# A change to a kernel

A Trainium2 kernel in Tile for eight cores. Each change is traced through the code before it is run; then its result is given, and at the end why.

## The inputs

From the reference program:

~~~python
kernel_name = 'mk_adj_preln_d2_adj_256_86b661'
~~~

The reference program's inputs, by name, type and shape, before any split over the cores:

~~~text
x: bfloat16 [3327, 256]
adj: bfloat16 [3327, 3327]
L0_gnn_weight: bfloat16 [256, 256]
L0_gnn_weight_u: bfloat16 [4, 64, 1]
L0_gnn_weight_v: bfloat16 [4, 64, 1]
L0_gnn_bias: bfloat16 [1, 256]
L0_gnn_proj_w: bfloat16 [256, 256]
L0_gnn_proj_b: bfloat16 [256]
L1_gnn_W1: bfloat16 [64, 256]
L1_gnn_W2: bfloat16 [64, 64]
L1_gnn_W3: bfloat16 [64, 256]
L1_gnn_U1: bfloat16 [2, 256, 256]
L1_gnn_U2: bfloat16 [2, 256, 256]
L1_gnn_ln_g: bfloat16 [256]
L1_gnn_ln_b: bfloat16 [256]
~~~

## The kernel

This version passes the check below. Parts that the changes do not touch are left out, as marked.

~~~python
import math
import concourse.bass as bass
import concourse.tile as tile
from concourse import mybir
from concourse.masks import make_identity
BF = mybir.dt.bfloat16
F32 = mybir.dt.float32
A = mybir.AluOpType
AF = mybir.ActivationFunctionType
AX = mybir.AxisListType
N = 3327
NP = 3328
OWN = 416
D = 256
GRP = [list(range(8))]
NEV = 6
CW = 208
PRE = 12
EARLY = 2
BOTH = 22
LATE = 8
LEAD = 10
W0, W1, W2 = 18, 4, 1
FMAX = 30.0
DVE_EVAC = (7, 9, 11)
SKEW = 2
NB = (7, 7, 6, 6)
GB = (0, 7, 14, 20)
VLO = 0.3
VHI = (1.02 * N) ** 0.5
def input_shard_spec():
    return {}
def rows(it):
    return 128 if it < 3 else 32
def cols(it):
    return slice(it * 128, it * 128 + rows(it))
def kernel(tc, ins, outs):
    nc = tc.nc
    v, s, g, pe, sp = nc.vector, nc.scalar, nc.gpsimd, nc.tensor, nc.sync
# ... lines 40 to 45 left out
    with (
        tc.tile_pool(name="const", bufs=1) as cp,
        tc.tile_pool(name="work", bufs=2) as wp,
        tc.tile_pool(name="ps", bufs=1, space=bass.MemoryType.PSUM) as pp,
    ):
        def big(name):
            return pp.tile([128, 2, 512], F32, name=name, tag="big", bufs=2)
        def tp(name):
            return pp.tile([128, 1024], BF, name=name, tag="tp", bufs=4)
        x_sb = cp.tile([128, 4, D], BF, name="x_sb")
        adjRs = [cp.tile([128, NP], BF, name="adjR%d" % a, tag="P%d" % a, bufs=1) for a in range(3)]
        adjS = cp.tile([32, NP], BF, name="adjS", tag="smallbuf", bufs=1)
        adjT = cp.tile([128, 26, OWN], BF, name="adjT")
        sp.dma_start(out=x_sb[:, 0:3, :], in_=ins["x"][bass.ds(off, 384), :].rearrange("(a p) d -> p a d", p=128))
        sp.dma_start(out=x_sb[0:32, 3, :], in_=ins["x"][bass.ds(off + 384, 32), :])
        W = cp.tile([128, 2, D + 4], BF, name="W")
        s.dma_start(out=W[:, :, 0:D], in_=ins["L0_gnn_weight"][:, :].rearrange("(c p) d -> p c d", p=128))
        uvb = cp.tile([128, 2, D], BF, name="uvb")
# ... lines 64 to 68 left out
        sp.dma_start(out=adjS[:, 0:2912], in_=ins["adj"][bass.ds(off + 384, 32), 0:2912])
        sp.dma_start(out=adjS[:, 2913:NP], in_=ins["adj"][bass.ds(off + 384, 32), 2912:N])
# ... lines 71 to 73 left out
        ident = cp.tile([128, 128], BF, name="ident")
        make_identity(nc, ident[:])
        ones1 = cp.tile([1, 128], BF, name="ones1")
        v.memset(ones1[:], 1.0)
        mone = cp.tile([128, 1], F32, name="mone")
        v.memset(mone[:], -1.0)
        bblk = cp.tile([128, 128], F32, name="bblk")
# ... lines 81 to 84 left out
        identf = cp.tile([128, 128], F32, name="identf")
        v.tensor_copy(identf[:], ident[:])
        onef = cp.tile([1, 1], F32, name="onef")
        v.memset(onef[:], 1.0)
        mhalf = cp.tile([128, 4], F32, name="mhalf")
        v.memset(mhalf[:], -0.5)
        phalf = cp.tile([128, 4], F32, name="phalf")
        v.memset(phalf[:], 0.5)
        w123 = cp.tile([64, D + D + 64], BF, name="w123")
        sp.dma_start(out=w123[:, 0:D], in_=ins["L1_gnn_W1"][:, :])
        sp.dma_start(out=w123[:, D:2 * D], in_=ins["L1_gnn_W3"][:, :])
        sp.dma_start(out=w123[:, 2 * D:], in_=ins["L1_gnn_W2"][:, :])
        brow = cp.tile([1, 2, D], BF, name="brow")
        sp.dma_start(out=brow[:, 0, :], in_=ins["L0_gnn_bias"][:, :])
        sp.dma_start(out=brow[:, 1, :], in_=ins["L0_gnn_proj_b"][:].unsqueeze(0))
        lnb = cp.tile([128, 2, D], BF, name="lnb")
        sp.dma_start(out=lnb[:, 0, :], in_=ins["L1_gnn_ln_g"][:].partition_broadcast(128))
        sp.dma_start(out=lnb[:, 1, :], in_=ins["L1_gnn_ln_b"][:].partition_broadcast(128))
        wst = cp.tile([128, 5, 2, D], BF, name="wst", tag="wst")
        sp.dma_start(out=wst[:, 0], in_=ins["L0_gnn_proj_w"][:, :].rearrange("(c p) d -> p c d", p=128))
# ... lines 105 to 107 left out
        def layernorm(src, dst, nm, func):
            mv = wp.tile([128, 4, 2], F32, name="mv" + nm, tag="mv")
            rs = wp.tile([128, 4, 2], F32, name="rs" + nm, tag="rs")
            v.memset(mv[:], 1.0)
            for it in range(4):
                r = rows(it)
                st = wp.tile([128, 6], F32, name="st" + nm, tag="st", bufs=4)
# ... lines 115 to 122 left out
        def transpose_rows(src, nm):
            ps = tp("tp" + nm)
            pv = ps[:, 0:832].rearrange("p (c n) -> p c n", c=2)
            for it in range(4):
                r = rows(it)
                for c in range(2):
                    pe.transpose(pv[:, c, cols(it)], src[:r, it, c * 128:c * 128 + 128], ident[:r, :r])
            dst = cp.tile([128, 2, OWN], BF, name="T" + nm)
            s.copy(dst[:], pv)
            return dst
        kall = cp.tile([128, NP], BF, name="kall")
        qTs = {n: cp.tile([128, OWN], BF, name="qT" + n) for n in "ab"}
        h0 = cp.tile([128, 4, D], BF, name="h0")
        layernorm(x_sb, h0, "a", AF.Relu)
        zf = cp.tile([128, 512], BF, name="zf")
        v.memset(zf[:], 0.0)
        def keep_warm(n):
            ps = tp("warm").bitcast(F32)
            for _ in range(n):
                pe.matmul(ps[:, 0:512], lhsT=ident[:], rhs=zf[:], start=True, stop=True)
        keep_warm(W0)
        h0T = transpose_rows(h0, "h0")
        wtmp = cp.tile([128, 2, 2, D], BF, name="wtmp", tag="adjX")
        wuv = cp.tile([128, 2, 2, 4], F32, name="wuv")
# ... lines 147 to 150 left out
        wvB = cp.tile([128, 2, 4, 128], BF, name="wvB")
        v.tensor_copy(wvB[:], wuv[:, 1].unsqueeze(3).broadcast_to([128, 2, 4, 128]))
        pay1 = cp.tile([128, 4, 268], BF, name="pay1")
        adjX = cp.tile([128, 4, 2, 128], BF, name="adjX", tag="adjX")
        rbc = cp.tile([128, 4, OWN], BF, name="rbc", tag="x2")
        g1 = cp.tile([128, 26, 268], BF, name="g1", tag="gA")
        wall = cp.tile([128, 26, 4], F32, name="wall")
        base = cp.tile([128, 4, D], F32, name="base")
        wT = cp.tile([128, 5, 2, D], BF, name="wT")
        wqk = cp.tile([128, 2, 2, 64], BF, name="wqk")
        w2t = cp.tile([64, 64], BF, name="w2t")
        def gather(parts, dst, src, F, cc, sem):
            i1 = cc.remote_dma_broadcast_einops(
                dst[:, 0:24, :].rearrange("p (r a) f -> p r a f", r=8), src[:, 0:3, :],
                remote_sem=sem, repeat="R p a f -> S p R a f")
            i2 = cc.remote_dma_broadcast_einops(
                dst[:, 24:26, :], src[0:32, 3, :], remote_sem=sem,
                repeat="R (u p) f -> S (R p) u f", sizes={"u": 2, "p": 16})
            return i1 + i2
        def support(it):
            r = rows(it)
            ps = big("sup%d" % it)
            for c in range(2):
                pe.matmul(ps[:r, 0, 0:D + 4], lhsT=h0T[:, c, cols(it)], rhs=W[:, c, :], start=(c == 0), stop=(c == 1))
            up = wp.tile([128, 4], F32, name="up%d" % it, tag="up", bufs=4)
            s.activation(up[:r], ps[:r, 0, D:D + 4], AF.Exp, scale=0.2)
            wf = wp.tile([128, 4], F32, name="wf%d" % it, tag="wf", bufs=4)
            s.activation(wf[:r], ps[:r, 0, D:D + 4], AF.Exp, scale=0.8)
            v.tensor_copy(pay1[:r, it, 260:264], wf[:r])
            v.tensor_tensor(pay1[:r, it, 264:268], wf[:r], pay1[:r, it, 260:264], op=A.subtract)
            pv = pay1[:r, it, 0:260].rearrange("p (h o) -> p h o", h=4)
            v.tensor_tensor(pv[:, :, 0:64], ps[:r, 0, 0:D].rearrange("p (h o) -> p h o", h=4),
                            up[:r].unsqueeze(2).broadcast_to([r, 4, 64]), op=A.mult)
            v.tensor_copy(pv[:, :, 64:65], up[:r].unsqueeze(2))
        def rowfac(h):
            ps = tp("f2_%d" % h).bitcast(F32)
            for c in range(2):
                pe.matmul(ps[:, 0:OWN], lhsT=wvB[:, c, h, :], rhs=h0T[:, c, :], start=(c == 0), stop=(c == 1))
            s.activation(rbc[:, h, :], ps[:, 0:OWN], AF.Exp, scale=0.8)
        def adj_blocks(jp):
            ps = tp("tj")
            pv = ps[:, 0:832].rearrange("p (b n) -> p b n", b=2)
            for b in range(2):
                jt = 2 * jp + b
                for it in range(4):
                    r = rows(it)
                    S = adjRs[it] if it < 3 else adjS
                    st = (jt // 3) * OWN + (jt % 3) * 128
                    pe.transpose(pv[:, b, cols(it)], S[:, st:st + 128] if jt < 24 else adjX[:r, it, jt - 24, :], ident[:r, :r])
            if jp in DVE_EVAC:
                v.tensor_copy(adjT[:, 2 * jp:2 * jp + 2, :], pv)
            else:
                s.copy(adjT[:, 2 * jp:2 * jp + 2, :], pv)
        def weight(m):
            ps = tp("wt%d" % m)
            for ci in range(2):
                for co in range(2):
                    pe.transpose(ps[:, ci * 256 + co * 128:ci * 256 + co * 128 + 128], wst[:, m, co, ci * 128:ci * 128 + 128], ident[:])
            s.copy(wT[:, m], ps[:, 0:512].rearrange("p (c d) -> p c d", c=2))
        def weight_qk():
            ps = tp("w3t")
            for c in range(2):
                pe.transpose(ps[:, c * 64:c * 64 + 64], w123[:, D + c * 128:D + c * 128 + 128], ident[:64, :64])
            pe.transpose(ps[:64, 128:192], w123[:, 2 * D:], ident[:64, :64])
            s.copy(wqk[:, 1], ps[:, 0:128].rearrange("p (c e) -> p c e", c=2))
            s.copy(w2t[:], ps[:64, 128:192])
            ps = tp("wq").bitcast(F32)
            for c in range(2):
                pe.matmul(ps[:, c * 64:c * 64 + 64], lhsT=w123[:, c * 128:c * 128 + 128], rhs=w2t[:], start=True, stop=True)
            s.copy(wqk[:, 0], ps[:, 0:128].rearrange("p (c e) -> p c e", c=2))
        def residual(it):
            r = rows(it)
            ps = tp("pj%d" % it).bitcast(F32)
            for c in range(2):
                pe.matmul(ps[:r, 0:D], lhsT=h0T[:, c, cols(it)], rhs=wT[:, 0, c, :], start=(c == 0), stop=False)
            for c in range(2):
                pe.matmul(ps[:r, 0:D], lhsT=ones1[:, 0:r], rhs=brow[:, c, :], start=False, stop=(c == 1))
            v.tensor_tensor(base[:r, it, :], ps[:r, 0:D], x_sb[:r, it, :], op=A.add)
        def acc(it):
            return accs[it // 2][:rows(it), it % 2, :]
        EF = {}
        def gat_weights(jt):
            nA = 1 if jt % 4 == 3 else 2
            E = wp.tile([128, 1664], BF, name="E", tag="ee", bufs=6)[:, 0:1248].rearrange("p (h n) -> p h n", h=3)
            F = wp.tile([128, OWN], BF, name="F", tag="F", bufs=4)
            EF[jt] = nA, E, F
            for h in range(4 - nA):
                v.tensor_scalar(E[:, h, :], rbc[:, h, :], wall[:, jt, h:h + 1], 1.0, op0=A.mult, op1=A.max)
            for h in range(4 - nA, 4):
                s.activation(F[:] if h == 3 else E[:, h, :], rbc[:, h, :], AF.Relu, bias=mone[:, 0:1], scale=wall[:, jt, h:h + 1])
        def gat_mask(jt):
            nA, E, F = EF[jt]
            v.tensor_tensor(E, E, adjT[:, jt, :].unsqueeze(1).broadcast_to([128, 3, OWN]), op=A.mult)
            g.tensor_tensor(F[:], F[:], adjT[:, jt, :], op=A.mult)
        def gat_sum(jt):
            nA, E, F = EF[jt]
            for it in range(4):
                c0 = (4 - nA) * 65
                pe.matmul(acc(it)[:, c0:260], lhsT=adjT[:, jt, cols(it)], rhs=g1[:, jt, c0:260],
                          start=(jt == 0), stop=False, skip_group_check=True)
                for h in range(4):
                    src = E[:, h, cols(it)] if h < 3 else F[:, cols(it)]
                    pe.matmul(acc(it)[:, h * 65:h * 65 + 65], lhsT=src, rhs=g1[:, jt, h * 65:h * 65 + 65],
                              start=False, stop=(jt == 25), skip_group_check=True)
        for it in range(4):
            r = rows(it)
            S = adjRs[it] if it < 3 else adjS
            for u in range(2):
                last = g.tensor_copy(adjX[:r, it, u, :].rearrange("p (r l) -> p r l", r=8),
                              S[:, :].rearrange("p (r l) -> p r l", r=8)[:, :, 384 + 16 * u:400 + 16 * u])
        chk = cp.tile([128, 12], F32, name="chk")
        f2c = cp.tile([128, 4, 4], F32, name="f2c")
        v.memset(chk[:], 0.0)
        v.memset(f2c[:], 0.0)
        def binary(i, src):
            n = src.free_size()
            o = wp.tile([128, 1664], BF, name="o", tag="ee", bufs=6)[:, 0:n]
            if len(src.shape) == 3:
                o = o.rearrange("p (a b) -> p a b", a=src.shape[1])
            v.scalar_tensor_tensor(o, src, 0.0, src, op0=A.not_equal, op1=A.not_equal, accum_out=chk[:, i:i + 1])
        def own_f2():
            ps = tp("f2c").bitcast(F32)[:, 0:16].rearrange("p (i h) -> p i h", i=4)
            for it in range(4):
                for c in range(2):
                    pe.matmul(ps[:rows(it), it, :], lhsT=h0T[:, c, cols(it)], rhs=wvB[:, c, :, 0], start=(c == 0), stop=(c == 1))
            s.copy(f2c[:, 0:3], ps[:, 0:3])
            s.copy(f2c[0:32, 3], ps[0:32, 3])
        def verdict():
            whi = g1[:, :, 260:264]
            def sum_up():
                ps = tp("vd").bitcast(F32)
                pe.matmul(ps[0:1, 0:1], lhsT=chk[:, 11:12], rhs=bone[:], start=True, stop=True)
                v.tensor_scalar(flag[:], ps[0:1, 0:1], 0.0, None, op0=A.is_gt)
            return [lambda: v.tensor_reduce(chk[:, 7:8], whi, axis=AX.XY, op=A.max),
                    lambda: v.tensor_reduce(chk[:, 8:9], whi, axis=AX.XY, op=A.min, negate=True),
                    lambda: v.tensor_reduce(chk[:, 9:10], f2c[:], axis=AX.XY, op=A.max),
                    lambda: v.tensor_reduce(chk[:, 10:11], f2c[:], axis=AX.XY, op=A.min, negate=True),
                    lambda: v.tensor_tensor(chk[:, 7:11], chk[:, 7:11], lim[:], op=A.is_gt),
                    lambda: v.tensor_reduce(chk[:, 11:12], chk[:, 0:11], axis=AX.X, op=A.add),
                    sum_up]
        flag = cp.tile([1, 1], mybir.dt.int32, name="flag")
        lim = cp.tile([128, 4], F32, name="lim")
        for i, x in enumerate((math.exp(0.8 * FMAX), -math.exp(-0.8 * FMAX), FMAX, FMAX)):
            v.memset(lim[:, i:i + 1], x)
        bone = cp.tile([128, 1], F32, name="bone")
# ... lines 296 to 302 left out
        ET = mybir.EngineType
        with tc.manual_schedule(engines={ET.PE, ET.DVE, ET.Activation}):
            def binary_half(i):
                binary(i, adjRs[i // 2][:, i % 2 * 1664:i % 2 * 1664 + 1664])
            binary_half(0)
            binary_half(1)
# ... lines 309 to 312 left out
            binary_half(2)
            with tc.collective(replica_groups=GRP, shared_outs=[g1[:]], sems=1) as cc:
                inc = gather(None, g1, pay1, 268, cc, cc.sems[0])
                cc.wait_inc(cc.sems[0], inc, acquire=[g1[:]])
            for jp in range(3):
                adj_blocks(jp)
            for h in range(4):
                rowfac(h)
            own_f2()
            for jp in range(3, LEAD):
                adj_blocks(jp)
                if jp < 6:
                    binary_half(jp)
            v.tensor_tensor(wall[:], g1[:, :, 260:264], g1[:, :, 264:268], op=A.add)
            accs = [big("acc0"), big("acc1")]
            units = [(adj_blocks, jp) for jp in range(LEAD, 13)] + [(weight, m) for m in range(5)] + [(residual, i) for i in range(4)]
            units += [(binary, 6, adjT[:, :, 384:416])] + [(f,) for f in verdict()]
            gat_weights(0)
            for jt in range(26 + SKEW):
                if jt < 25:
                    gat_weights(jt + 1)
                if jt < 26:
                    gat_mask(jt)
                if units and jt > 0:
                    f = units.pop(0)
                    f[0](*f[1:])
                if jt >= SKEW:
                    gat_sum(jt - SKEW)
            weight_qk()
        x1 = cp.tile([128, 4, D], F32, name="x1")
        h2 = cp.tile([128, 4, 258], BF, name="h2")
        v.memset(h2[:, :, 256:258], 1.0)
        for it in range(4):
            r = rows(it)
            av = acc(it)[:, 0:260].rearrange("p (h o) -> p h o", h=4)
            rec = wp.tile([128, 4], F32, name="rec", tag="rec", bufs=4)
            v.tensor_scalar(rec[:r], av[:, :, 64:65].rearrange("p h o -> p (h o)"), 1e-30, None, op0=A.max)
            v.reciprocal(rec[:r], rec[:r])
            xv = x1[:r, it, :].rearrange("p (h o) -> p h o", h=4)
            v.tensor_tensor(xv, av[:, :, 0:64], rec[:r].unsqueeze(2).broadcast_to([r, 4, 64]), op=A.mult)
        def masked_softmax_gat():
            hT = cp.tile([128, 26, OWN], BF, name="hT", tag="AT", bufs=1)[:].rearrange("p a b -> p (a b)")
            hTa = hT[:, 0:2 * NP].rearrange("p (c n) -> p c n", c=2)
            e = hT[:, 2 * NP:3 * NP]
            F1 = cp.tile([128, NP], F32, name="F1", tag="gx")
            wuB = wp.tile([128, 2, 4, 128], BF, name="wuB", tag="ee", bufs=6)
            v.tensor_copy(wuB[:], wuv[:, 0].unsqueeze(3).broadcast_to([128, 2, 4, 128]))
            st6 = wp.tile([128, 8], F32, name="st6", tag="st6", bufs=1)
            xt = wp.tile([128, D], BF, name="xt", tag="ee", bufs=6)
            hb = wp.tile([128, D], BF, name="hb", tag="ee", bufs=6)
            for k in range(26):
                if k == 22:
                    sp.dma_start(out=xt[0:96, :], in_=ins["x"][2816:2912, :])
                    sp.dma_start(out=xt[96:128, :], in_=ins["x"][2911:2943, :])
                else:
                    st = k * 128 - (k > 22)
                    sp.dma_start(out=xt[:], in_=ins["x"][st:st + 128, :])
                v.bn_stats(st6[:, 0:6], xt[:])
                v.bn_aggr(st6[:, 6:8], st6[:, 0:6])
                v.tensor_scalar(st6[:, 7:8], st6[:, 7:8], 1e-5, None, op0=A.add)
                g.tensor_tensor(st6[:, 0:1], st6[:, 7:8], mhalf[:, 0:1], op=A.pow)
                v.scalar_tensor_tensor(st6[:, 1:2], st6[:, 6:7], -1.0, st6[:, 0:1], op0=A.mult, op1=A.mult)
                s.activation(hb[:], xt[:], AF.Relu, bias=st6[:, 1:2], scale=st6[:, 0:1])
                ps = tp("fh")
                for c in range(2):
                    pe.transpose(ps[:, c * 128:c * 128 + 128], hb[:, c * 128:c * 128 + 128], ident[:])
                s.copy(hTa[:, :, k * 128:k * 128 + 128], ps[:, 0:256].rearrange("p (c n) -> p c n", c=2))
                ps = tp("fs").bitcast(F32)
                for c in range(2):
                    pe.matmul(ps[:, 0:D], lhsT=hTa[:, c, k * 128:k * 128 + 128], rhs=W[:, c, 0:D], start=(c == 0), stop=(c == 1))
                s.copy(g1[:, k, 0:D], ps[:, 0:D])
            fm = wp.tile([128, 16], F32, name="fm", tag="fm", bufs=1)
            for h in range(4):
                for ch in range(8):
                    ps = tp("ff").bitcast(F32)
                    for c in range(2):
                        pe.matmul(ps[:, 0:OWN], lhsT=wuB[:, c, h, :], rhs=hTa[:, c, ch * OWN:ch * OWN + OWN], start=(c == 0), stop=(c == 1))
                    s.copy(F1[:, ch * OWN:ch * OWN + OWN], ps[:, 0:OWN])
                for it in range(4):
                    r = rows(it)
                    S = adjRs[it] if it < 3 else adjS
                    def scores(ch):
                        c = slice(ch * 832, ch * 832 + 832)
                        l1 = wp.tile([128, 832], F32, name="l1", tag="ee", bufs=6)
                        l2 = wp.tile([128, 832], F32, name="l2", tag="ee", bufs=6)
                        v.tensor_scalar(l1[:r], F1[:r, c], f2c[:r, it, h:h + 1], None, op0=A.add)
                        v.scalar_tensor_tensor(l1[:r], l1[:r], 0.2, l1[:r], op0=A.mult, op1=A.max)
                        v.tensor_tensor(l1[:r], l1[:r], S[:r, c], op=A.mult)
                        v.tensor_scalar(l2[:r], S[:r, c], 0.0, -1e30, op0=A.is_equal, op1=A.mult)
                        v.tensor_tensor(l1[:r], l1[:r], l2[:r], op=A.add)
                        return l1
                    for ch in range(4):
                        v.tensor_reduce(fm[:r, ch:ch + 1], scores(ch)[:r], axis=AX.X, op=A.max)
                    v.tensor_reduce(fm[:r, 4:5], fm[:r, 0:4], axis=AX.X, op=A.max)
                    v.tensor_scalar(fm[:r, 5:6], fm[:r, 4:5], -1e29, fm[:r, 4:5], op0=A.is_gt, op1=A.mult)
                    v.tensor_scalar(fm[:r, 5:6], fm[:r, 5:6], -1.0, None, op0=A.mult)
                    for ch in range(4):
                        s.activation(e[:r, ch * 832:ch * 832 + 832], scores(ch)[:r], AF.Exp, bias=fm[:r, 5:6], accum_out=fm[:r, 8 + ch:9 + ch])
                    v.tensor_reduce(fm[:r, 6:7], fm[:r, 8:12], axis=AX.X, op=A.add)
                    v.tensor_scalar(fm[:r, 6:7], fm[:r, 6:7], 1e-30, None, op0=A.max)
                    v.reciprocal(fm[:r, 7:8], fm[:r, 6:7])
                    ac = tp("fa").bitcast(F32)
                    for k in range(26):
                        ps = tp("fe")
                        pe.transpose(ps[:, 0:r], e[:r, k * 128:k * 128 + 128], ident[:r, :r])
                        eT = wp.tile([128, 128], BF, name="eT", tag="ee", bufs=6)
                        s.copy(eT[:, 0:r], ps[:, 0:r])
                        pe.matmul(ac[:r, 0:64], lhsT=eT[:, 0:r], rhs=g1[:, k, h * 64:h * 64 + 64], start=(k == 0), stop=(k == 25))
                    v.tensor_scalar(x1[:r, it, h * 64:h * 64 + 64], ac[:r, 0:64], fm[:r, 7:8], None, op0=A.mult)
        unsafe = nc.values_load(flag[0:1, 0:1], min_val=0, max_val=1,
                                skip_runtime_bounds_check_because="flag is the 0/1 result of a comparison")
        with tc.If(unsafe > 0, preferred_fallthrough_block=False):
            masked_softmax_gat()
        def turn(src, dst, it, copy):
            r = rows(it)
            ps = tp("tn")
            pv = ps[:, 0:2 * r].rearrange("p (c n) -> p c n", c=2)
            for c in range(2):
                pe.transpose(pv[:, c, :], src[:r, it, c * 128:c * 128 + 128], ident[:r, :r])
            copy(dst[:, :, cols(it)], pv)
        def project(k, XT, dst, it, copy):
            ps = tp("pr").bitcast(F32)
            for c in range(2):
                pe.matmul(ps[:64, 0:rows(it)], lhsT=wqk[:, k, c, :], rhs=XT[:, c, cols(it)], start=(c == 0), stop=(c == 1))
            copy(dst[0:64, cols(it)], ps[:64, 0:rows(it)])
        h2T = cp.tile([128, 2, OWN], BF, name="h2T")
        kTs = {n: cp.tile([64, OWN], BF, name="kT" + n) for n in "ab"}
        mvb = wp.tile([128, 4, 2], F32, name="mvb", tag="mv")
        rsb = wp.tile([128, 4, 2], F32, name="rsb", tag="rs")
        v.memset(mvb[:], 1.0)
        for pr in ((0, 1), (2, 3)):
            for it in pr:
                r = rows(it)
                st = wp.tile([128, 6], F32, name="stb", tag="st", bufs=4)
                v.tensor_tensor(x1[:r, it, :], x1[:r, it, :], base[:r, it, :], op=A.add)
                v.bn_stats(st[:r], x1[:r, it, :])
                v.bn_aggr(mvb[:r, it, :], st[:r])
            sl = slice(pr[0], pr[1] + 1)
            v.tensor_scalar(rsb[:, sl, 1], mvb[:, sl, 1], 1e-5, None, op0=A.add)
            g.tensor_tensor(rsb[:, sl, 0], rsb[:, sl, 1], mhalf[:, sl], op=A.pow)
            v.scalar_tensor_tensor(rsb[:, sl, 1], mvb[:, sl, 0], -1.0, rsb[:, sl, 0], op0=A.mult, op1=A.mult)
            for it in pr:
                r = rows(it)
                s.activation(h2[:r, it, 0:D], x1[:r, it, :], AF.Relu, bias=rsb[:r, it, 1:2], scale=rsb[:r, it, 0:1])
                turn(h2, h2T, it, s.copy)
                project(1, h2T, kTs["a"], it, v.tensor_copy)
        for it in range(4):
            project(0, h2T, qTs["a"], it, v.tensor_copy)
        onesb = cp.tile([128, 128], BF, name="onesb")
        g.memset(onesb[:], 1.0)
        nident = cp.tile([128, 128], BF, name="nident")
        v.tensor_scalar(nident[:], ident[:], -1.0, None, op0=A.mult)
        HF = NP // 2
        HA = 1872
        def search(Ps, Z, fill, share, ahead):
            def t2(nm, w=2):
                return wp.tile([128, w], F32, name=nm, tag=nm)
            I32 = mybir.dt.int32
            junk = wp.tile([128, 896], BF, name="junk", tag="junk", bufs=1)
            tl = wp.tile([128, 4], F32, name="tl", tag="tl")
            G = []
            for gi, its in enumerate(((1, 3), (0, 2))):
# ... lines 475 to 479 left out
                for nm in ("LO", "NW0", "NW1", "HI"):
                    c[nm] = wp.tile([128, 2, 2], F32, name=nm + str(gi), tag=nm + str(gi), bufs=1)
                c["tt"] = t2("tt%d" % gi)
                v.tensor_scalar(c["tt"][:], zz, 1.0 / N, None, op0=A.mult)
                g.tensor_tensor(c["rt"][:], c["tt"][:], phalf[:, 0:2], op=A.pow)
                v.tensor_scalar(c["T"][:], zz, 0.9, None, op0=A.mult)
                v.tensor_copy(c["Tp"][:], c["T"][:])
                v.tensor_tensor(c["ZT"][:], zz, c["T"][:], op=A.subtract)
                v.tensor_copy(c["LO"][:, 1, :], c["ZT"][:])
                v.tensor_scalar(c["HI"][:, 1, :], c["T"][:], -1.0, None, op0=A.mult)
                v.tensor_scalar(c["LO"][:, 0, :], c["rt"][:], VLO, None, op0=A.mult)
                v.tensor_scalar(c["HI"][:, 0, :], c["rt"][:], VHI, None, op0=A.mult)
                v.tensor_copy(c["NW0"][:, 0, :], c["rt"][:])
                c["hi"] = c["HI"]
                G.append(c)
            for k in range(NEV):
                for gi, c in enumerate(G):
# ... lines 497 to 500 left out
                    d = wp.tile([128, 2, 2], F32, name="d", tag="d%d" % gi)
                    p0 = Ps[its[0]]
                    split = k > 0 or gi
                    if split:
                        g.tensor_scalar(nt[:, 0:1], tt[:, 0:1], -1.0, None, op0=A.mult)
                        junk2 = wp.tile([128, HA], BF, name="junk2", tag="junk2", bufs=1)
                        s.activation(junk2[:], p0[:, 0:HA], AF.Sign, bias=nt[:, 0:1], accum_out=sg[:, 0:1])
                        s.activation(junk2[:], p0[:, 0:HA], AF.Relu, bias=nt[:, 0:1], accum_out=sg[:, 1:2])
                        g.tensor_scalar(nt[:, 1:2], sg[:, 0:1], float(HA), tt[:, 0:1], op0=A.add, op1=A.mult)
                        g.tensor_scalar(nt[:, 2:3], nt[:, 1:2], -0.5, T[:, 0:1], op0=A.mult, op1=A.add)
                        g.tensor_tensor(Tp[:, 0:1], nt[:, 2:3], sg[:, 1:2], op=A.subtract)
                    work = ([(0, HA, NP)] if split else [(0, 0, HF), (0, HF, NP)]) + ([(1, 0, HF), (1, HF, NP)] if gi else [])
                    acc_, accb = {}, None
                    if gi and k == NEV - 1:
                        ahead()
                    for j, c0, c1 in work:
                        e1 = wp.tile([128, HF], BF, name="e1", tag="ee", bufs=6)
                        e2 = wp.tile([128, HF], BF, name="e2", tag="ee", bufs=6)
                        p_ = Ps[its[j]]
                        n = c1 - c0
                        v.tensor_scalar(e1[:, 0:n], p_[:, c0:c1], tt[:, j:j + 1], None, op0=A.max)
                        v.tensor_scalar(e2[:, 0:n], p_[:, c0:c1], tt[:, j:j + 1], tt[:, j:j + 1], op0=A.is_lt, op1=A.mult)
                        first = j not in acc_
                        if first:
                            accb = accb if acc_ else big("ss%d" % gi)
                            acc_[j] = accb[:, j, :]
                        last = c1 == NP
                        for e_, w_ in ((e1, ident), (e2, nident)):
                            for m in range(0, n, CW):
                                w = min(CW, n - m)
                                pe.matmul(acc_[j][:, 0:w], lhsT=w_[:], rhs=e_[:, m:m + w], start=(first and m == 0 and e_ is e1),
                                          stop=(last and m + w == n and e_ is e2), skip_group_check=True)
                    if gi == 0:
                        v.scalar_tensor_tensor(junk[:], Ps[3][:], tt[:, 1:2], Ps[3][:], op0=A.is_ge, op1=A.mult, accum_out=sg[:, 3:4])
                        ps = tp("ss").bitcast(F32)
                        pe.matmul(ps[:, 0:1], lhsT=bblk[:], rhs=sg[:, 3:4], start=True, stop=True)
                        v.tensor_copy(S[:, 1:2], ps[:, 0:1])
                    fill(share)
                    for j in acc_:
                        v.tensor_reduce(S[:, j:j + 1], acc_[j][:, 0:CW], axis=AX.X, op=A.add)
                    v.tensor_tensor(ge, S[:, 0:2], Tp[:], op=A.is_ge)
                    v.tensor_tensor(nw[:, 1, :], S[:, 0:2], Tp[:], op=A.subtract)
                    gm = ge.bitcast(I32).unsqueeze(1).broadcast_to([128, 2, 2])
                    if k == 0:
                        v.tensor_tensor(q, ZT[:], nw[:, 1, :], op=A.subtract)
                        v.scalar_tensor_tensor(q, ZT[:], 0.01, q, op0=A.mult, op1=A.max)
                        v.reciprocal(r, q)
                        v.tensor_tensor(r, r, nw[:, 1, :], op=A.mult)
                    v.copy_predicated(LO[:], gm, nw[:])
                    v.copy_predicated(nw[:], gm, hi[:])
                    c["hi"] = hi = nw
                    if k == 0:
                        v.tensor_scalar(r, r, 0.3, 1.0, op0=A.mult, op1=A.add)
                        v.tensor_scalar(r, r, 0.62, 7.0, op0=A.max, op1=A.min)
                        v.tensor_tensor(r, r, r, op=A.mult)
                        vn = nxt[:, 0, :]
                        v.tensor_tensor(vn, r, rt[:], op=A.mult)
                    else:
                        v.tensor_tensor(d[:], hi[:], LO[:], op=A.subtract)
                        if k < NEV - 1:
                            v.reciprocal(r, d[:, 1, :])
                            v.tensor_tensor(r, LO[:, 1, :], r, op=A.mult)
                            v.tensor_scalar(r, r, -0.9, -0.1, op0=A.max, op1=A.min)
                            vn = nxt[:, 0, :]
                        else:
                            v.scalar_tensor_tensor(r, ZT[:], 0.05, LO[:, 1, :], op0=A.mult, op1=A.min)
                            v.tensor_tensor(r, r, hi[:, 1, :], op=A.add)
                            v.tensor_scalar(r, r, 0.0, -1.0, op0=A.is_gt, op1=A.mult)
                            vn = ge
                        v.tensor_tensor(r, d[:, 0, :], r, op=A.mult)
                        v.tensor_tensor(vn, LO[:, 0, :], r, op=A.subtract)
                    if k < NEV - 1:
                        c["tt"] = t2("tt%d" % gi)
                        v.tensor_tensor(c["tt"][:], vn, vn, op=A.mult)
                    else:
                        v.tensor_tensor(tl[:, its[0]:its[1] + 1:its[1] - its[0]], vn, vn, op=A.mult)
            return tl
        P3 = cp.tile([128, 896], BF, name="P3")
        v.memset(P3[:], 0.0)
        def attention(kT, qT, nm, during, rhs, dst, after):
# ... lines 581 to 588 left out
            P = [cp.tile([128, NP], BF, name="P%d%s" % (it, nm), tag="P%d" % it, bufs=1) for it in range(3)]
            mx = wp.tile([128, 4, 8], F32, name="mx", tag="mx")
            Z4 = wp.tile([128, 4, 8], F32, name="Z4", tag="Z4")
            nmx = wp.tile([128, 4], F32, name="negm", tag="negm")
            Z = wp.tile([128, 4], F32, name="Z", tag="Z")
            def logit_chunk(it, ch):
                ps = big("lg")
                for b in range(2):
                    pe.matmul(ps[:, b, 0:OWN], lhsT=qT[:, cols(it)], rhs=kall[:, (2 * ch + b) * OWN:(2 * ch + b + 1) * OWN], start=True, stop=True)
                return ps
            def logit_fold():
                ps = big("lg")
                for q in range(4):
                    n = NB[q] * 128
                    for b in range(2):
                        m = 512 if b == 0 else n - 512
                        st = GB[q] * 128 + b * 512
                        pe.matmul(ps[32 * q:32 * q + 32, b, 0:m], lhsT=qT[:, cols(3)], rhs=kall[:, st:st + m], start=True, stop=True)
                return ps
            zp = wp.tile([128, 1], F32, name="zp", tag="zp")
            def max_chunk(it, ch):
                if it == 1 and ch > 0:
                    for b in (2 * ch, 2 * ch + 1):
                        ps = tp("mx").bitcast(F32)
                        pe.matmul(ps[:, 0:OWN], lhsT=qT[:, cols(it)], rhs=kall[:, b * OWN:(b + 1) * OWN], start=True, stop=True)
                        v.tensor_reduce(mx[:, it, b - 1:b], ps[:, 0:OWN], axis=AX.X, op=A.max)
                else:
                    ps = logit_chunk(it, ch)
                    v.tensor_reduce(mx[:, it, ch:ch + 1], ps[:, :, 0:OWN], axis=AX.XY, op=A.max)
                if ch == 3:
                    v.tensor_reduce(nmx[:, it:it + 1], mx[:, it, 0:7 if it == 1 else 4], axis=AX.X, op=A.max, negate=True)
            def exp_chunk(it, ch):
                for b in (2 * ch, 2 * ch + 1):
                    ps = tp("ex").bitcast(F32)
                    pe.matmul(ps[:, 0:OWN], lhsT=qT[:, cols(it)], rhs=kall[:, b * OWN:(b + 1) * OWN], start=True, stop=True)
                    s.activation(P[it][:, b * OWN:(b + 1) * OWN], ps[:, 0:OWN], AF.Exp, bias=nmx[:, it:it + 1], accum_out=Z4[:, it, b:b + 1])
            def row_sum(it):
                v.tensor_reduce(Z[:, it:it + 1], Z4[:, it, :], axis=AX.X, op=A.add)
            with tc.manual_schedule(engines={ET.PE, ET.DVE, ET.Activation}):
# ... lines 628 to 634 left out
                m1 = wp.tile([1, 128], F32, name="m1", tag="m1")
# ... lines 636 to 657 left out
                n3 = wp.tile([128, 4, 3], BF, name="n3", tag="n3")
                nr = wp.tile([128, 2, 4], F32, name="nr", tag="nr")
# ... lines 660 to 667 left out
            AT = cp.tile([128, 26, OWN], BF, name="AT" + nm, tag="AT", bufs=1)
            def prob_t(jt):
                ps = tp("pT").bitcast(F32)
                pe.matmul(ps[:, 0:OWN], lhsT=kall[:, jt * 128:jt * 128 + 128], rhs=qT[:, 0:OWN], start=True, stop=True)
                s.activation(AT[:, jt, :], ps[:, 0:OWN], AF.Exp)
            def max_rows():
                pt = tp("n3").bitcast(F32)
                for it in range(4):
                    pe.matmul(pt[64:67, cols(it)], lhsT=n3[:rows(it), it, :], rhs=ident[:rows(it), :rows(it)], start=True, stop=True)
                s.copy(qT[64:67, :], pt[64:67, 0:OWN])
# ... lines 678 to 680 left out
            def fill(n):
                for u in units[:n]:
                    u()
                del units[:n]
# ... lines 685 to 688 left out
            tB = wp.tile([128, OWN], BF, name="tB", tag="tB")
            def cut(it):
                r, cs = rows(it), cols(it)
                dg = wp.tile([128, 128], BF, name="dg", tag="dg", bufs=4)
                v.tensor_scalar(dg[:r, :r], ident[:r, :r], t[:r, it:it + 1], None, op0=A.mult)
                pt = tp("tB").bitcast(F32)
                pe.matmul(pt[:, 0:r], lhsT=onesb[:r, :], rhs=dg[:r, :r], start=True, stop=True)
                s.copy(tB[:, cs], pt[:, 0:r])
            def keep(o, n):
                msk = wp.tile([128, 1664], BF, name="msk", tag="ee", bufs=6)[:, 0:n * OWN].rearrange("p (j n) -> p j n", j=n)
                v.tensor_tensor(msk, AT[:, o:o + n], tB[:].unsqueeze(1).broadcast_to([128, n, OWN]), op=A.is_ge)
                v.tensor_tensor(AT[:, o:o + n], AT[:, o:o + n], msk, op=A.mult)
            sums = []
            def mix(it, jt):
                if not sums:
                    sums.extend([big("mA"), big("mB")])
                a_ = sums[it // 2][:rows(it), it % 2, :]
                pe.matmul(a_[:, 0:257], lhsT=AT[:, jt, cols(it)], rhs=rhs(jt), start=(jt == 0), stop=(jt == 25), skip_group_check=True)
                if jt == 25:
                    row_scale(it, a_, None, nm, dst)
# ... lines 709 to 741 left out
        def row_tile(it, XT_, rhs, addown, nm, dst, alloc):
            for u in row_units(it, XT_, rhs, addown, nm, dst, alloc):
                u()
        def row_units(it, XT_, rhs, addown, nm, dst, alloc):
            box = []
            def mm(jt):
                if jt == 0:
                    t_ = alloc("m" + nm)
                    box.append(t_[:rows(it), 0, :] if alloc is big else t_.bitcast(F32)[:rows(it), :])
                pe.matmul(box[0][:, 0:257], lhsT=XT_[:, jt, cols(it)], rhs=rhs(jt), start=(jt == 0), stop=(jt == 25 and addown is None))
                if jt == 25:
                    if addown is not None:
                        r = rows(it)
                        pe.matmul(box[0][:, 0:257], lhsT=ident[:r, :r], rhs=addown[:r, it, 0:257], start=False, stop=True)
                    row_scale(it, box[0], addown, nm, dst)
            return [lambda jt=jt: mm(jt) for jt in range(26)]
        def row_scale(it, a_, addown, nm, dst):
            r = rows(it)
            rec = wp.tile([128, 1], F32, name="rc" + nm, tag="rc", bufs=4)
            v.reciprocal(rec[:r], a_[:, 256:257])
            if addown is not None:
                s.activation(dst[:r, it, 0:D], a_[:, 0:D], AF.Copy, scale=rec[:r, 0:1])
            else:
                v.tensor_scalar(dst[:r, it, 0:D], a_[:, 0:D], rec[:r, 0:1], None, op0=A.mult)
        def spread_rows(XT_, rhs, addown, nm, dst):
            return [u for it in (3, 0, 1, 2) for u in row_units(it, XT_, rhs, addown, nm, dst, tp)]
        x2 = cp.tile([128, 4, D], F32, name="x2", tag="x2")
        gx = cp.tile([128, 26, 258], BF, name="gx", tag="gx")
        xf = cp.tile([128, 4, 258], BF, name="xf", tag="xf")
        xa = cp.tile([128, 4, 258], BF, name="xa")
        v.memset(xf[:, :, 256:258], 1.0)
        v.memset(xa[:, :, 256:258], 1.0)
        def during_a():
            with tc.collective(replica_groups=GRP, shared_outs=[gx[:]], sems=1) as cc:
                inc = gather(None, gx, h2, 258, cc, cc.sems[0])
                cc.wait_inc(cc.sems[0], inc, acquire=[gx[:]])
            return spread_rows(adjT, lambda jt: gx[:, jt, 0:257], h2, "f", xf)
        xaT = cp.tile([128, 2, OWN], BF, name="xaT")
        after_a = (lambda it: turn(xa, xaT, it, s.copy), lambda it: project(1, xaT, kTs["b"], it, v.tensor_copy))
        attention(kTs["a"], qTs["a"], "a", during_a, lambda jt: gx[:, jt, 0:257], xa, after_a)
        for it in range(4):
            project(0, xaT, qTs["b"], it, v.tensor_copy)
        xfT = transpose_rows(xf, "xf")
        gf = cp.tile([128, 26, 258], BF, name="gf", tag="gx")
        ga = cp.tile([128, 26, 258], BF, name="ga", tag="gA")
        xf2 = cp.tile([128, 4, 258], BF, name="xf2")
        xa2 = cp.tile([128, 4, 258], BF, name="xa2")
        def during_b():
            with tc.collective(replica_groups=GRP, shared_outs=[gf[:], ga[:]], sems=1) as cc:
                inc = gather(None, gf, xf, 258, cc, cc.sems[0]) + gather(None, ga, xa, 258, cc, cc.sems[0])
                cc.wait_inc(cc.sems[0], inc, acquire=[gf[:], ga[:]])
            return spread_rows(adjT, lambda jt: gf[:, jt, 0:257], xf, "g", xf2)
        yo = cp.tile([128, 4, D], BF, name="yo", tag="xf")
        xf2T = cp.tile([128, 2, OWN], BF, name="xf2T")
        xa2T = cp.tile([128, 2, OWN], BF, name="xa2T")
        eps = cp.tile([128, 1], F32, name="eps")
        g.memset(eps[:], 1e-5)
        for it in range(4):
            g.tensor_tensor(base[:rows(it), it, :], x1[:rows(it), it, :], lnb[:rows(it), 1, :], op=A.add)
        def first_b(it):
            turn(xf2, xf2T, it, v.tensor_copy)
            turn(xa2, xa2T, it, s.copy)
        def second_b(it):
# ... lines 805 to 811 left out
            st = wp.tile([128, 6], F32, name="stz", tag="st", bufs=4)
            mv = wp.tile([128, 4], F32, name="mvz", tag="mvz", bufs=4)
# ... lines 814 to 822 left out
        gy = cp.tile([128, 8, 3, D], BF, name="gy", tag="gx")
        gz = cp.tile([32, 8, D], BF, name="gz", tag="wst")
# ... lines 825 to 842 left out
~~~

## The check

Each version is built for the chip and then run in the instruction-level simulator with its race detector on. The run must end, and the outputs must be finite and agree with the reference within bounds. A version can fail by a data race, a semaphore race, a deadlock, NaN or inf, wrong values, a read of memory that it has not written, or a refusal by the build. The simulator fills memory that was never written with NaN and refuses most reads of bytes that still belong to an earlier tile. Tile gives a tile its slot at its first write; tiles of one tag take their slots in the order in which the code first writes them, while other ready work may be reordered; a deadlock over slots is found when the kernel is built.

## Change 1, to the kernel above

~~~diff
--- before.py
+++ after.py
@@ -356,10 +356,11 @@
             e = hT[:, 2 * NP:3 * NP]
             F1 = cp.tile([128, NP], F32, name="F1", tag="gx")
             wuB = wp.tile([128, 2, 4, 128], BF, name="wuB", tag="ee", bufs=6)
-            v.tensor_copy(wuB[:], wuv[:, 0].unsqueeze(3).broadcast_to([128, 2, 4, 128]))
-            st6 = wp.tile([128, 8], F32, name="st6", tag="st6", bufs=1)
+            g.tensor_copy(wuB[:], wuv[:, 0].unsqueeze(3).broadcast_to([128, 2, 4, 128]))
+            sm = wp.tile([128, 8], F32, name="sm", tag="sm", bufs=1)
             xt = wp.tile([128, D], BF, name="xt", tag="ee", bufs=6)
             hb = wp.tile([128, D], BF, name="hb", tag="ee", bufs=6)
+            xc = wp.tile([128, D], F32, name="xc", tag="ee", bufs=6)
             for k in range(26):
                 if k == 22:
                     sp.dma_start(out=xt[0:96, :], in_=ins["x"][2816:2912, :])
@@ -367,12 +368,13 @@
                 else:
                     st = k * 128 - (k > 22)
                     sp.dma_start(out=xt[:], in_=ins["x"][st:st + 128, :])
-                v.bn_stats(st6[:, 0:6], xt[:])
-                v.bn_aggr(st6[:, 6:8], st6[:, 0:6])
-                v.tensor_scalar(st6[:, 7:8], st6[:, 7:8], 1e-5, None, op0=A.add)
-                g.tensor_tensor(st6[:, 0:1], st6[:, 7:8], mhalf[:, 0:1], op=A.pow)
-                v.scalar_tensor_tensor(st6[:, 1:2], st6[:, 6:7], -1.0, st6[:, 0:1], op0=A.mult, op1=A.mult)
-                s.activation(hb[:], xt[:], AF.Relu, bias=st6[:, 1:2], scale=st6[:, 0:1])
+                s.activation(xc[:], xt[:], AF.Copy, accum_out=sm[:, 0:1])
+                g.tensor_scalar(sm[:, 1:2], sm[:, 0:1], -1.0 / D, None, op0=A.mult)
+                s.activation(xc[:], xt[:], AF.Identity, bias=sm[:, 1:2])
+                s.activation(hb[:], xc[:], AF.Square, accum_out=sm[:, 2:3])
+                g.tensor_scalar(sm[:, 3:4], sm[:, 2:3], 1.0 / D, 1e-5, op0=A.mult, op1=A.add)
+                g.tensor_tensor(sm[:, 4:5], sm[:, 3:4], mhalf[:, 0:1], op=A.pow)
+                s.activation(hb[:], xc[:], AF.Relu, scale=sm[:, 4:5])
                 ps = tp("fh")
                 for c in range(2):
                     pe.transpose(ps[:, c * 128:c * 128 + 128], hb[:, c * 128:c * 128 + 128], ident[:])
@@ -395,22 +397,32 @@
                         c = slice(ch * 832, ch * 832 + 832)
                         l1 = wp.tile([128, 832], F32, name="l1", tag="ee", bufs=6)
                         l2 = wp.tile([128, 832], F32, name="l2", tag="ee", bufs=6)
-                        v.tensor_scalar(l1[:r], F1[:r, c], f2c[:r, it, h:h + 1], None, op0=A.add)
-                        v.scalar_tensor_tensor(l1[:r], l1[:r], 0.2, l1[:r], op0=A.mult, op1=A.max)
-                        v.tensor_tensor(l1[:r], l1[:r], S[:r, c], op=A.mult)
-                        v.tensor_scalar(l2[:r], S[:r, c], 0.0, -1e30, op0=A.is_equal, op1=A.mult)
-                        v.tensor_tensor(l1[:r], l1[:r], l2[:r], op=A.add)
+                        g.tensor_scalar(l1[:r], F1[:r, c], f2c[:r, it, h:h + 1], None, op0=A.add)
+                        g.tensor_scalar(l2[:r], l1[:r], 0.2, None, op0=A.mult)
+                        g.tensor_tensor(l1[:r], l1[:r], l2[:r], op=A.max)
+                        g.tensor_tensor(l1[:r], l1[:r], S[:r, c], op=A.mult)
+                        g.tensor_scalar(l2[:r], S[:r, c], 0.0, -1e30, op0=A.is_equal, op1=A.mult)
+                        g.tensor_tensor(l1[:r], l1[:r], l2[:r], op=A.add)
                         return l1
                     for ch in range(4):
-                        v.tensor_reduce(fm[:r, ch:ch + 1], scores(ch)[:r], axis=AX.X, op=A.max)
-                    v.tensor_reduce(fm[:r, 4:5], fm[:r, 0:4], axis=AX.X, op=A.max)
-                    v.tensor_scalar(fm[:r, 5:6], fm[:r, 4:5], -1e29, fm[:r, 4:5], op0=A.is_gt, op1=A.mult)
-                    v.tensor_scalar(fm[:r, 5:6], fm[:r, 5:6], -1.0, None, op0=A.mult)
+                        l1 = scores(ch)
+                        w = 832
+                        while w > 13:
+                            w //= 2
+                            g.tensor_tensor(l1[:r, 0:w], l1[:r, 0:w], l1[:r, w:2 * w], op=A.max)
+                        for i in range(1, w):
+                            g.tensor_tensor(l1[:r, 0:1], l1[:r, 0:1], l1[:r, i:i + 1], op=A.max)
+                        g.tensor_copy(fm[:r, ch:ch + 1], l1[:r, 0:1])
+                    g.tensor_tensor(fm[:r, 0:2], fm[:r, 0:2], fm[:r, 2:4], op=A.max)
+                    g.tensor_tensor(fm[:r, 4:5], fm[:r, 0:1], fm[:r, 1:2], op=A.max)
+                    g.tensor_scalar(fm[:r, 5:6], fm[:r, 4:5], -1e29, -1.0, op0=A.is_gt, op1=A.mult)
+                    g.tensor_tensor(fm[:r, 5:6], fm[:r, 5:6], fm[:r, 4:5], op=A.mult)
                     for ch in range(4):
                         s.activation(e[:r, ch * 832:ch * 832 + 832], scores(ch)[:r], AF.Exp, bias=fm[:r, 5:6], accum_out=fm[:r, 8 + ch:9 + ch])
-                    v.tensor_reduce(fm[:r, 6:7], fm[:r, 8:12], axis=AX.X, op=A.add)
-                    v.tensor_scalar(fm[:r, 6:7], fm[:r, 6:7], 1e-30, None, op0=A.max)
-                    v.reciprocal(fm[:r, 7:8], fm[:r, 6:7])
+                    g.tensor_tensor(fm[:r, 8:10], fm[:r, 8:10], fm[:r, 10:12], op=A.add)
+                    g.tensor_tensor(fm[:r, 6:7], fm[:r, 8:9], fm[:r, 9:10], op=A.add)
+                    g.tensor_scalar(fm[:r, 6:7], fm[:r, 6:7], 1e-30, None, op0=A.max)
+                    g.tensor_tensor(fm[:r, 7:8], fm[:r, 6:7], mone[:r, :], op=A.pow)
                     ac = tp("fa").bitcast(F32)
                     for k in range(26):
                         ps = tp("fe")
@@ -418,8 +430,8 @@
                         eT = wp.tile([128, 128], BF, name="eT", tag="ee", bufs=6)
                         s.copy(eT[:, 0:r], ps[:, 0:r])
                         pe.matmul(ac[:r, 0:64], lhsT=eT[:, 0:r], rhs=g1[:, k, h * 64:h * 64 + 64], start=(k == 0), stop=(k == 25))
-                    v.tensor_scalar(x1[:r, it, h * 64:h * 64 + 64], ac[:r, 0:64], fm[:r, 7:8], None, op0=A.mult)
-        unsafe = nc.values_load(flag[0:1, 0:1], min_val=0, max_val=1,
+                    s.activation(x1[:r, it, h * 64:h * 64 + 64], ac[:r, 0:64], AF.Copy, scale=fm[:r, 7:8])
+        unsafe = nc.values_load(flag[0:1, 0:1], engines=(ET.Pool, ET.Activation, ET.PE, ET.SP), min_val=0, max_val=1,
                                 skip_runtime_bounds_check_because="flag is the 0/1 result of a comparison")
         with tc.If(unsafe > 0, preferred_fallthrough_block=False):
             masked_softmax_gat()
~~~

### Trace

1. Hunks in order.
   - Hunk 1: the `wuB` copy moves to `g`. `st6` (tag "st6", [128,8] F32) becomes `sm` (tag "sm", same shape). A new `xc` [128,256] F32 joins tag "ee" (bufs=6).
   - Hunk 2: the layernorm statistics move from `bn_stats`/`bn_aggr` on VectorE to ScalarE sums plus GpSimd arithmetic on `sm` columns 0 to 4.
   - Hunk 3: `scores` moves to `g`, with `l2` reused as scratch. The row maximum becomes a halving tree on `l1`. The `fm` columns 0 to 12 are then combined on `g`, with a `pow` using `mone` as the reciprocal.
   - Hunk 4: the final scaling from PSUM `ac` into `x1` moves to `s.activation`. `values_load` gets `engines=(ET.Pool, ET.Activation, ET.PE, ET.SP)`.

2. Does any instruction of the conditional body still run on VectorE, which no longer loads the flag? Walking `masked_softmax_gat`: `g.tensor_copy(wuB…)`, `sp.dma_start`, `s.activation` and `g` statistics, `pe.transpose`, `s.copy`, `pe.matmul`, `s.copy(g1…)`, then `pe`/`s.copy(F1…)`. Next come `scores` on `g`, the maximum on `g`, Exp on `s`, the sums on `g`, transposes on `pe`, `s.copy(eT…)`, and finally `s.activation(x1…)`. No `v.` line and no `nc.any` remains. The four engines used are Pool, Activation, PE and SP, exactly the listed ones. `ET` is bound earlier by `ET = mybir.EngineType`, before the `values_load` line.

3. Does any `g` operand lie in PSUM? The Trainium skill's PSUM page forbids GpSimd any PSUM access. Inputs: `wuv`, `sm`, `mhalf`, `F1`, `f2c`, `S` (adjRs or adjS), `l1`, `l2`, `fm`, `mone` all come from `cp` or `wp`, which are SBUF pools. The one former VectorE read of PSUM, `ac[:r, 0:64]`, went to ScalarE, which may read it. Its form `AF.Copy, scale=fm[:r, 7:8]` matches `row_scale`, which also scales a PSUM tile per partition.

4. Statistics, k=0. `xt` arrives by DMA. Copy into `xc` with `accum_out=sm[:, 0:1]` gives the row sum. `sm[:,1]` = -sum/256. `Identity` with that bias rewrites `xc` as x − mean. `Square` of `xc` writes `hb` (discarded) and `sm[:,2]` as the sum of squares. `sm[:,3]` = that/256 + 1e-5. `sm[:,4]` = power −0.5, as `mhalf` holds −0.5. Relu with that scale gives relu((x − mean)·rstd), equal to the old value. Columns are each written before they are read. The accumulators are F32, so no low-precision sum arises.

5. Can trips k=0 and k=1 collide on the shared `sm`, `xc`, `hb`? Each is one tile with all its accesses tracked. The k=1 Copy into `xc` follows the k=0 Relu on the same engine, and the write-after-read is tracked. The `sm` crossings between Pool and ScalarE get generated waits. k=22 splits the load 96 + 32, filling 128 rows; k=25 starts at 3199 and ends at 3327 = N.

6. Slots of tag "ee". First writes in order: `wuB`, `xt`, `xc`, `hb`: 4 of 6. After the k loop the last three are freed, since their last readers are there; `wuB` stays until the h=3 matmuls. `scores` needs two at once, `l1` and `l2`, and `eT` one. Held at once at the tightest: `wuB` plus `l1`, `l2`, with three more for the next call. Declaring `xc` after `hb` while writing it first changes nothing, as a slot comes at first write. Could a later `l1` need a slot whose release lies behind itself? Each `l1` is read by its own tree or Exp, each `l2` by the last add, each `eT` by its matmul, all earlier in code. No cycle forms.

7. Space: `xc` is 1024 bytes per partition against the 3328 of an `E` tile, so the slot does not grow; `sm` replaces 32 bytes with 32. Closed.

8. `scores` algebra: `l1` = F1 + f2, `l2` = 0.2·`l1`, `l1` = max of both (leaky relu), times the mask, then `l2` is rewritten as −1e30 where S is 0, and added. The old result is unchanged. Rewriting `l2` after its use in the max is a tracked same-tile hazard on one queue, and each partition stays on its own Q7 core. Operands mix F32 with BF as `g.tensor_tensor(base…lnb…)` does. The per-partition scalar `f2c[:r, it, h:h + 1]` has the form of `tt[:, 0:1]` in a `g.tensor_scalar` of `search`.

9. Tree: w starts at 832; trips give 416, 208, 104, 52, 26, 13. At w=26 the test `w > 13` holds, giving 13; then it stops. First trip reads [0:416] and [416:832], the last [0:13] and [13:26]. The closing loop runs i = 1 to 12, covering all 13. Output equals in0 exactly and in1 is disjoint, so no partial overlap. `fm[:, ch]` then receives the maximum.

10. Combining: `fm[0:2]` = max with `fm[2:4]`, then column 4 is the maximum of four. Column 5 = (max > −1e29)·(−1), then times max: −max, or 0 for an empty row. That is the old sign and guard. Columns 8 to 11 come from four Exp accumulators; 8:10 += 10:12, then 6 = 8 + 9. After the floor 1e-30 the power −1 is at most about 1e30, finite in F32. `mone` is memset to −1.0 before the layer, shape [128,1], sliced to r rows.

11. Engine rules for ScalarE: Copy, Identity, Square, Relu and Exp. The skill's ScalarE page puts cheap functions in every table set as filler, and the back end inserts loads, so no stale table is met. Legality of each comparison on GpSimd is not listed in the skill; `pow`, `mult`, `add` and `subtract` are already used there by the kernel.

12. The branch join. Could VectorE run past the conditional and read `x1` early? The line `v.tensor_tensor(x1[:r, it, :], x1[:r, it, :], base…)` reads what ScalarE writes inside, and `e1`/`msk` later take "ee" slots used inside. The body is scheduled as one discrete unit with generated waits, so the dependency runs through ScalarE's, Pool's and PE's counters rather than VectorE's own branch. Likewise, entry must see VectorE's writes of `x1` and `flag`; these are ordinary tracked dependencies. Whether the counters balance when the branch is skipped rests on the builder; no printed line breaks it.

13. Weighing: the arithmetic, slots, operand memories and tree bounds all hold, and no VectorE line survives in the body. The riskiest access is VectorE's read of `x1` after a branch that it does not take part in; the tracked dependency on `s.activation(x1…)` closes it. A lesser risk is a GpSimd opcode refusal. The forecast is a pass.

Verdict before the run: it passes the check (chance of passing: 77 in 100).

### Result

The version was refused by the build.

~~~text
AssertionError: tensor_tensor on nc.gpsimd: max with in0 dt.float32, in1 dt.float32 and out dt.float32 has no Pool-engine datapath: with a floating-point out the Pool engine runs only pow, or add, subtract and mult on floating-point inputs (neuron-cc: NCC_IBIR766 "the Pool engine only supports pow/add/subtract/mult for float TensorTensor", or NCC_IXCG966 / NCC_IXCG083 when in0 is a 32- or 64-bit integer); use nc.vector.tensor_tensor
~~~

## Trying a fix

The message names a `tensor_tensor` on `nc.gpsimd` with `max`, where in0, in1 and out are all float32. A floating-point Pool `tensor_tensor` may only be pow, add, subtract or mult. The first such line traced is the leaky step in `scores`, `g.tensor_tensor(l1[:r], l1[:r], l2[:r], op=A.max)`. Step 11 left this legality open. The same slip stands in the halving tree, in its closing loop and in the two lines that combine the `fm` columns. With the `engines=` list of `values_load` kept, a repair must keep VectorE out of the body, since VectorE no longer loads the flag. The leaky value is 0.2x plus 0.8 max(x, 0). The tree can select by a 0/1 comparison of the difference. A select is exact beside -1e30, where adding back a rectified difference would lose the score. Single columns can use `tensor_scalar` with a per-partition scalar.

~~~diff
--- before.py
+++ after.py
@@ -399,6 +399,7 @@
                         l2 = wp.tile([128, 832], F32, name="l2", tag="ee", bufs=6)
                         g.tensor_scalar(l1[:r], F1[:r, c], f2c[:r, it, h:h + 1], None, op0=A.add)
-                        g.tensor_scalar(l2[:r], l1[:r], 0.2, None, op0=A.mult)
-                        g.tensor_tensor(l1[:r], l1[:r], l2[:r], op=A.max)
+                        g.tensor_scalar(l2[:r], l1[:r], 0.0, 0.8, op0=A.max, op1=A.mult)
+                        g.tensor_scalar(l1[:r], l1[:r], 0.2, None, op0=A.mult)
+                        g.tensor_tensor(l1[:r], l1[:r], l2[:r], op=A.add)
                         g.tensor_tensor(l1[:r], l1[:r], S[:r, c], op=A.mult)
                         g.tensor_scalar(l2[:r], S[:r, c], 0.0, -1e30, op0=A.is_equal, op1=A.mult)
@@ -407,13 +408,20 @@
                     for ch in range(4):
                         l1 = scores(ch)
+                        sel = wp.tile([128, 416], F32, name="sel", tag="ee", bufs=6)
                         w = 832
                         while w > 13:
                             w //= 2
-                            g.tensor_tensor(l1[:r, 0:w], l1[:r, 0:w], l1[:r, w:2 * w], op=A.max)
+                            g.tensor_tensor(sel[:r, 0:w], l1[:r, 0:w], l1[:r, w:2 * w], op=A.subtract)
+                            g.tensor_scalar(sel[:r, 0:w], sel[:r, 0:w], 0.0, None, op0=A.is_gt)
+                            g.tensor_tensor(l1[:r, 0:w], l1[:r, 0:w], sel[:r, 0:w], op=A.mult)
+                            g.tensor_scalar(sel[:r, 0:w], sel[:r, 0:w], -1.0, 1.0, op0=A.mult, op1=A.add)
+                            g.tensor_tensor(l1[:r, w:2 * w], l1[:r, w:2 * w], sel[:r, 0:w], op=A.mult)
+                            g.tensor_tensor(l1[:r, 0:w], l1[:r, 0:w], l1[:r, w:2 * w], op=A.add)
                         for i in range(1, w):
-                            g.tensor_tensor(l1[:r, 0:1], l1[:r, 0:1], l1[:r, i:i + 1], op=A.max)
+                            g.tensor_scalar(l1[:r, 0:1], l1[:r, 0:1], l1[:r, i:i + 1], None, op0=A.max)
                         g.tensor_copy(fm[:r, ch:ch + 1], l1[:r, 0:1])
-                    g.tensor_tensor(fm[:r, 0:2], fm[:r, 0:2], fm[:r, 2:4], op=A.max)
-                    g.tensor_tensor(fm[:r, 4:5], fm[:r, 0:1], fm[:r, 1:2], op=A.max)
+                    g.tensor_scalar(fm[:r, 4:5], fm[:r, 0:1], fm[:r, 1:2], None, op0=A.max)
+                    g.tensor_scalar(fm[:r, 4:5], fm[:r, 4:5], fm[:r, 2:3], None, op0=A.max)
+                    g.tensor_scalar(fm[:r, 4:5], fm[:r, 4:5], fm[:r, 3:4], None, op0=A.max)
                     g.tensor_scalar(fm[:r, 5:6], fm[:r, 4:5], -1e29, -1.0, op0=A.is_gt, op1=A.mult)
                     g.tensor_tensor(fm[:r, 5:6], fm[:r, 5:6], fm[:r, 4:5], op=A.mult)
~~~

Every remaining Pool `tensor_tensor` in the body is add, subtract, mult or pow on floating-point inputs. The select multiplies one side by 1 and the other by 0, so finite values, -1e30 included, come through exactly. `sel` takes 1664 bytes in an "ee" slot of 3328 and is live beside `wuB` and `l1`, within six. The main risk is that Pool `tensor_scalar` refuses `max`, `is_gt` or `is_equal`; a fault elsewhere in the branch could also have been hidden. Chance of passing: 77 in 100.

The patched version passed the check.

The run confirms that the build takes the select, the leaky sum and `tensor_scalar` with `max`, `is_gt` and `is_equal` on Pool; it was not run on a chip. The patch cures the fault for the check and keeps VectorE out of the body. It gives up the one-instruction halving step, now six on Pool. Whether the inputs take the branch is not shown, so the select's values are not proven.

## Why change 1 failed

The rule that decides the case comes from the build: with a floating-point output, a `tensor_tensor` on Pool may be only pow, or add, subtract or mult on floating-point inputs. Before the change VectorE took these maxima, by `scalar_tensor_tensor` with `op1=A.max` and by `tensor_reduce`, so the rule did not reach them. It is a rule for `tensor_tensor`: the `tensor_scalar` maxima on Pool pass.

On a chip. The build refuses this version, so no program exists and nothing reaches a chip.

The trace in hindsight. Step 8 checked the algebra of `scores` and found a precedent for mixed dtypes in an add, but never asked whether max itself is a legal two-tensor operation on Pool. Step 9 counted the tree's bounds correctly and left the same question open, and step 10 left it open for the two maxima that combine the `fm` columns.

Step 11 came closest. It listed pow, mult, add and subtract as the operations already used there, left the comparisons open, and went on without naming max. Step 13 then called an opcode refusal a lesser risk.

The printed passing kernel gave a warning: every shown `g.tensor_tensor` uses mult, pow, subtract or add, and none uses max. A new operation with no precedent deserved more weight. The comparisons were not the fault: the patched version keeps them as `tensor_scalar` on Pool and passes.

Step 1 gave the `fm` columns as 0 to 12, but the code uses 0 to 11. This did not affect the result.

To carry over. When elementwise work moves from VectorE to GpSimd, check the operation of each `tensor_tensor` with a floating-point output: the build takes only pow, or add, subtract and mult on floating-point inputs, there, so a `tensor_tensor` max is refused although a `tensor_scalar` max is not.
